# A change to a kernel

A Trainium2 kernel in raw Bass. Each change is traced through the code before it is run; then its result is given, and at the end why.

## The inputs

From the reference program:

~~~python
kernel_name = 'mk_gnn_resnorm_d1_gnn_r32_82b123'
~~~

The reference program's inputs, by name, type and shape:

~~~text
x: float32 [50000, 160]
src: int32 [50000]
dst: int32 [50000]
edge_attr_4: float32 [50000, 4]
edge_attr_8: float32 [50000, 8]
node_vec1: float32 [50000, 1]
L0_gnn_sc_w0: float32 [64, 64]
L0_gnn_sc_w1: float32 [32, 32]
L0_gnn_lin1_w0: float32 [64, 64]
L0_gnn_lin1_w1: float32 [32, 32]
L0_gnn_fc_w1: float32 [8, 64]
L0_gnn_fc_w2: float32 [64, 192]
L0_gnn_lin2_w0: float32 [96, 64]
L0_gnn_lin2_w1: float32 [96, 32]
L0_gnn_lin3_w: float32 [96, 1]
~~~

## The kernel

This version passes the check below. Parts that the changes do not touch are left out, as marked.

~~~python
import concourse.bass as bass
from concourse import mybir
from contextlib import ExitStack
import math
import numpy as np
P = 128
NS, NV, MU = 64, 96, 32
ROW = NS + NV
ROWA = ROW + 1
NW = 2 * NS + 2 * MU
EDGE_S = 8
OUTW = ROWA + MU
G = 4
SPARE = 8
RING = 48
X_RING = 48
GATHER_SEMS = 16
AHEAD = 60
TAIL = 10
HANDED = 2.0 ** -8
SLOTS = 4
CHUNK = 4
ROUNDS = 2
ZEROING = 3
BATCH = 7
LOADED = 3
STAGED = 4
Y_RING = 18
FETCHED = (150, 221, 292, 363)
LOAD_REGS = 16
EPS = 1e-5
NEIGHBORS = 16.0
CONSTANTS = {
    "ident": (P, P), "weight": (P, 2 * P), "fc_w1": (2 * EDGE_S, 2 * NS), "fc_w2": (P, NW), "lin1_a": (P, ROW),
    "lin1_b": (NS, 2 * NS), "lin2_a": (P, NS + 1 + MU), "lin2_b": (P, OUTW), "sc_a": (P, ROW), "sc_b": (P, 2 * NS),
}
def batches_of(groups, first, last):
    sizes = first + [BATCH] * ((groups - sum(first) - sum(last)) // BATCH) + last
    starts = [sum(sizes[:b]) for b in range(len(sizes))]
    return list(zip(starts, sizes))
def wait(eng, sem, count):
    if count > 0:
        eng.wait_ge(sem, count)
def gnn_program(nc, edge_tiles, xa, x_odd, x_last, src, src_rows, dst, dst_rows, ea4, ea8t, constants, acc, out):
    fp32, i32, u16 = mybir.dt.float32, mybir.dt.int32, mybir.dt.uint16
    ALU, ACT = mybir.AluOpType, mybir.ActivationFunctionType
    NT = dst.shape[1]
    NPAIR = NT // 2
    NG = NT // G
    NODES = NT * P
    BATCHES = batches_of(NG, [2, BATCH - 2], [])
    NB = len(BATCHES)
    LOAD_OF = [(b, i) for b, (_, count) in enumerate(BATCHES) for i in range(count)]
    STATS = batches_of(NG, [], [4, BATCH - 4])
    NK = len(STATS)
    STAT_OF = [(k, i) for k, (_, count) in enumerate(STATS) for i in range(count)]
    TAIL_FIRST, TAIL_MIDDLE, TAIL_LAST = (STATS[NK - k][0] for k in (3, 2, 1))
    def after(k):
        g, count = STATS[k]
        return g + count
    def batch_rows(t, b):
        g, count = BATCHES[b]
        return t[g * G * P:(g + count) * G * P, :].rearrange("(p j) c -> p j c", p=P)
    def x_slot(pair):
        return (pair - NPAIR) % X_RING
    def group_rows(t, s):
        b, i = LOAD_OF[s]
        return batch_rows(t, b)[:, i * G:(i + 1) * G, :]
    def gathered_up_to(pair):
        return 16 * sum(n < edge_tiles and n not in FETCHED
                        for g in range(pair % GATHER_SEMS, pair + 1, GATHER_SEMS) for n in (2 * g, 2 * g + 1))
    def wait_gathered(eng, pair):
        eng.wait_ge(gathered[pair % GATHER_SEMS], gathered_up_to(pair))
        for i, n in enumerate(FETCHED):
            if n // 2 == pair:
                eng.wait_ge(fetched[i % 2], (i // 2 + 1) * P * 16)
    def wait_x(eng, b):
        eng.wait_ge(xn_in[b % LOADED], 16 * (BATCHES[b % LOADED][1] + b // LOADED))
    ZEROS = acc.shape[0] // (SPARE * P)
    acc_z = acc.rearrange("(c p k) r -> c p (k r)", p=P, k=SPARE)
    with ExitStack() as ctx:
        def sb(name, shape, dt=fp32):
            return ctx.enter_context(nc.sbuf_tensor(name, shape, dt))
        def ps(name):
            return ctx.enter_context(nc.psum_tensor(name, [P, 512], fp32))
        def sem(name):
            return ctx.enter_context(nc.semaphore(name))
        constants_sb = sb("constants_sb", [P, constants.shape[1]])
        views, column = [], 0
        for rows, columns in CONSTANTS.values():
            views.append(constants_sb[0:rows, column:column + columns])
            column += columns
        ident_sb, weight_sb, fc_w1_sb, fc_w2_sb, lin1_a_sb, lin1_b_sb, lin2_a_sb, lin2_b_sb, sc_a_sb, sc_b_sb = views
        half_pi = sb("half_pi", [P, 1])
        back = sb("back", [P, 2])
        dst_f = sb("dst_f", [P, NT])
        spare_row = sb("spare_row", [P, NT], i32)
        to_spare = sb("to_spare", [P, NT])
        ea4_sb = sb("ea4_sb", [P, NT, 4])
        src_sb = sb("src_sb", [P, NT], i32)
        row_sb = sb("row_sb", [P, NT], i32)
        dst_i = row_sb
        is_last = sb("is_last", [P, NT])
        dstrow_sb = sb("dstrow_sb", [P, ROUNDS, 2 * CHUNK + 1, P], u16)
        CS_COLUMNS = LOADED * BATCH * G * ROWA
        shared = sb("shared", [P, CS_COLUMNS + Y_RING * G * ROW])
        cs_sb = shared[:, 0:CS_COLUMNS].rearrange("p (b j c) -> p b j c", b=LOADED, c=ROWA)
        y_sb = shared[:, CS_COLUMNS:CS_COLUMNS + Y_RING * G * ROW].rearrange("p (s j c) -> p s j c", s=Y_RING, c=ROW)
        at = 0
        def edge(columns):
            nonlocal at
            at += columns
            return shared[:, at - columns:at]
        comb_sb = edge(RING * 2 * ROWA).rearrange("p (s j c) -> p s j c", s=RING, j=2)
        feat_sb = edge(SLOTS * 2 * OUTW).rearrange("p (s j c) -> p s j c", s=SLOTS, j=2)
        xt_sb = edge(2 * 3 * P).rearrange("p (s c) -> p s c", s=2)
        h_sb = edge(2 * P).rearrange("p (s c) -> p s c", s=2)
        f_sb = edge(2 * 2 * ROW).rearrange("p (s j c) -> p s j c", s=2, j=2)
        q_sb = edge(SLOTS * 2 * 4).rearrange("p (s j c) -> p s j c", s=SLOTS, j=2)
        tm_sb = edge(2 * 3 * MU).rearrange("p (j d c) -> p j d c", j=2, d=3)
        ts_sb = edge(2 * MU).rearrange("p (j c) -> p j c", j=2)
        pa_sb = edge(2 * 2 * P).rearrange("p (s j c) -> p s j c", s=2, j=2)
        pb_sb = edge(2 * 2 * P).rearrange("p (s j c) -> p s j c", s=2, j=2)
        pt_sb = edge(2 * 4 * P).rearrange("p (s c) -> p s c", s=2)
        vq_sb = edge(2 * MU * 3).rearrange("p (j c d) -> p j c d", j=2, d=3)
# ... lines 126 to 129 left out
        XL_COLUMNS = LOADED * BATCH * G * (ROW - P)
# ... lines 131 to 137 left out
        NJ = BATCH * G
        angles = sb("angles", [P, 3, NJ])
        turns = sb("turns", [P, BATCH, G + 1])
        reduced = sb("reduced", [P, BATCH, G + 1])
        red = sb("red", [P, 2, NJ])
        redabs = sb("redabs", [P, NJ])
        trig = sb("trig", [P, 2, 2, NJ])
        trig_a = sb("trig_a", [P, 2, 2, NJ])
        stats = sb("stats", [P, 2, NJ, 9])
        mdiff = sb("mdiff", [P, NJ])
        mdiff2 = sb("mdiff2", [P, BATCH, G + 1])
        msum = sb("msum", [P, BATCH, G + 1])
        newton = sb("newton", [P, 2, 4, NJ])
        centred = sb("centred", [P, BATCH, G + 1])
        factors = sb("factors", [P, 2, 2, BATCH, G + 1])
        factors2 = sb("factors2", [P, 2, BATCH, G + 1])
        rstd_mean = sb("rstd_mean", [P, STAGED, 2, NJ])
        shift = sb("shift", [P, STAGED, NJ])
        XTZ, FPT, OC, W = (ctx.enter_context(nc.psum_tensor(n, [P, 2, 512], fp32)) for n in ("XTZ", "FPT", "OC", "W"))
        XT, Z, F, PT, OUT, COMB = XTZ[:, 0, :], XTZ[:, 1, :], FPT[:, 0, :], FPT[:, 1, :], OC[:, 0, :], OC[:, 1, :]
        xnt_banks = (XTZ, FPT)
        sc_banks = (W, OC)
        consts = sem("consts")
        idx_in = sem("idx_in")
        zeroed_tile = sem("zeroed_tile")
        acc_zeroed = [sem(f"acc_zeroed{s}") for s in range(ZEROING)]
        prep = sem("prep")
        weights_scaled = sem("weights_scaled")
        gathered = [sem(f"gathered{s}") for s in range(GATHER_SEMS)]
        fetched = [sem(f"fetched{s}") for s in range(2)]
        src_in = sem("src_in")
        e8_in = [sem(f"e8_in{s}") for s in range(ROUNDS)]
        dstrow_in = [sem(f"dstrow_in{s}") for s in range(ROUNDS)]
        scattered = [sem(f"scattered{j}") for j in range(2)]
        xt_ready, z_ready, f_ready, w_ready = sem("xt_ready"), sem("z_ready"), sem("f_ready"), sem("w_ready")
        prodt_ready, out_ready, comb_ready = sem("prodt_ready"), sem("out_ready"), sem("comb_ready")
        h_done, xt_copied, f_copied, pt_copied = sem("h_done"), sem("xt_copied"), sem("f_copied"), sem("pt_copied")
        out_copied, comb_copied = sem("out_copied"), sem("comb_copied")
        q_done, prod_done, feat_done = sem("q_done"), sem("prod_done"), sem("feat_done")
        row_done = sem("row_done")
        tm_done, ts_done, vq_done, same_done, spare_done = (sem(n) for n in ("tm_done", "ts_done", "vq_done", "same_done", "spare_done"))
        last_done = sem("last_done")
        xn_in = [sem(f"xn_in{s}") for s in range(LOADED)]
        xl_in = [sem(f"xl_in{s}") for s in range(LOADED)]
        acc_in = [sem(f"acc_in{s}") for s in range(LOADED)]
        stored = [sem(f"stored{s}") for s in range(Y_RING)]
        xnt_ready, xnt_copied, sc_ready = sem("xnt_ready"), sem("xnt_copied"), sem("sc_ready")
        multiplied, angled, red_done, abs_done, trig_done, triga_done = (
            sem(n) for n in ("multiplied", "angled", "red_done", "abs_done", "trig_done", "triga_done"))
        times_sine, x_added, y_done, stats_done = sem("times_sine"), sem("x_added"), sem("y_done"), sem("stats_done")
        moments, root_done, mean_done, shift_done = (
            sem(n) for n in ("moments", "root_done", "mean_done", "shift_done"))
        norm_done, norm_pool, norm_dve = sem("norm_done"), sem("norm_pool"), sem("norm_dve")
        chain = sem("chain")
        block = ctx.enter_context(nc.Block())
        @block.sync
        def _(sp):
            sp.dma_start(src_sb[:, :], src).then_inc(src_in, 16)
            sp.dma_start(constants_sb[:, :], constants).then_inc(consts, 16)
            sp.wait_ge(zeroed_tile, 1)
            for c in range(ZEROS):
                wait(sp, acc_zeroed[c % ZEROING], c // ZEROING * 16)
                sp.dma_start(acc_z[c, :, :], zeros[:, :]).then_inc(acc_zeroed[c % ZEROING], 16)
            for z in range(ZEROING):
                sp.wait_ge(acc_zeroed[z], 16 * len(range(z, ZEROS, ZEROING)))
            def fetch(i):
                n = FETCHED[i]
                g, j = n // 2, n % 2
                sp.wait_ge(xt_ready, g - X_RING + 1)
                sp.wait_ge(q_done, g - X_RING + 1)
                for first in range(0, P, LOAD_REGS):
                    rows = nc.values_load_multi_w_load_instructions(
                        src_rows[i:i + 1, first:first + LOAD_REGS], engines=[mybir.EngineType.SP],
                        min_val=0, max_val=NODES - 1, skip_runtime_bounds_check_because="an edge's source is a node of the graph")[1]
                    for r, row in enumerate(rows):
                        p = first + r
                        sp.dma_start(x_sb[p:p + 1, x_slot(g), j * ROWA:(j + 1) * ROWA], (xa, x_odd)[j][bass.ds(row, 1), :]
                                     ).then_inc(fetched[i % 2], 16)
            for i in range(len(FETCHED)):
                fetch(i)
            def ring_free(columns):
                pairs = min(NPAIR, NPAIR - X_RING + -(-columns // (2 * ROWA)))
                sp.wait_ge(xt_ready, pairs)
                sp.wait_ge(q_done, pairs)
            def load_x_last(b):
                g, count = BATCHES[b]
                if b < LOADED:
                    ring_free((b + 1) * BATCH * G * (ROW - P))
                else:
                    over, groups = BATCHES[b - LOADED]
                    sp.wait_ge(xnt_ready, over + groups)
                sp.dma_start(xl_sb[:, b % LOADED, 0:count * P], batch_rows(x_last, b).rearrange("p j c -> p (j c)")
                             ).then_inc(xl_in[b % LOADED], 16)
            def load_x(b):
                g, count = BATCHES[b]
                if b < LOADED:
                    for i in range(count):
                        ring_free(XL_COLUMNS + (b * BATCH + i + 1) * G * ROWA)
                        sp.dma_start(xn_sb[:, b, i * G:(i + 1) * G, :], batch_rows(xa, b)[:, i * G:(i + 1) * G, :]
                                     ).then_inc(xn_in[b], 16)
                else:
                    over, groups = BATCHES[b - LOADED]
                    sp.wait_ge(x_added, over + groups)
                    sp.wait_ge(xnt_ready, over + groups)
                    sp.wait_ge(triga_done, b - LOADED + 1)
                    sp.dma_start(xn_sb[:, b % LOADED, 0:count * G, :], batch_rows(xa, b)).then_inc(xn_in[b % LOADED], 16)
            def load_acc(b):
                g, count = BATCHES[b]
                if b >= LOADED:
                    over, groups = BATCHES[b - LOADED]
                    sp.wait_ge(y_done, over + groups)
                sp.dma_start(cs_sb[:, b % LOADED, 0:count * G, :], batch_rows(acc, b)).then_inc(acc_in[b % LOADED], 16)
            def store(s):
                sp.wait_ge(norm_done, s + 1)
                if s >= TAIL_FIRST:
                    sp.wait_ge(norm_pool, s + 1 - TAIL_FIRST)
                if s >= TAIL_MIDDLE:
                    sp.wait_ge(norm_dve, s + 1 - TAIL_MIDDLE)
                sp.dma_start(group_rows(out, s), y_sb[:, s % Y_RING, :, :]).then_inc(stored[s % Y_RING], 16)
# ... lines 257 to 260 left out
            for j in range(2):
                sp.wait_ge(scattered[j], 16 * len(range(j, edge_tiles, 2)))
            sp.wait_ge(comb_copied, NT)
            for b in range(LOADED):
                load_acc(b)
            stores = 0
            for b in range(LOADED, NB):
# ... lines 268 to 271 left out
                while stores < g - BATCH - 5:
                    store(stores)
                    stores += 1
            for s in range(stores, NG):
                if s != NG - 2:
                    store(s)
            for s in range(Y_RING):
                sp.wait_ge(stored[s], 16 * len(range(s, NG, Y_RING)))
        @block.gpsimd
        def _(pool):
            pool.memset(zeros[:, :], 0.0).then_inc(zeroed_tile, 1)
            pool.memset(half_pi[:, :], math.pi / 2).then_inc(prep, 1)
            pool.memset(back[:, :], 1.0 / HANDED).then_inc(prep, 1)
            pool.iota(spare_row[:, :], pattern=[[0, NPAIR], [P, 2]], base=NODES, channel_multiplier=1).then_inc(prep, 1)
            def gather(n):
                g, j = n // 2, n % 2
                sem_at, slot = g % GATHER_SEMS, x_slot(g)
                if j == 0 or n - 1 in FETCHED:
                    if g >= X_RING:
                        pool.wait_ge(xt_ready, g - X_RING + 1)
                        pool.wait_ge(q_done, g - X_RING + 1)
                    if g >= GATHER_SEMS:
                        pool.wait_ge(gathered[sem_at], gathered_up_to(g - GATHER_SEMS))
                pool.indirect_dma_start(
                    out=x_sb[:, slot, j * ROWA:(j + 1) * ROWA], out_offset=None, in_=(xa, x_odd)[j],
                    in_offset=bass.IndirectOffsetOnAxis(ap=src_sb[:, n:n + 1], axis=0),
                ).then_inc(gathered[sem_at], 16)
            def scatter(t):
                k, j = t // 2, t % 2
                if j == 0:
                    pool.wait_ge(row_done, k + 1)
                pool.wait_ge(comb_copied, t + 1)
                if k > 0:
                    pool.wait_ge(scattered[j], 16 * k)
                pool.indirect_dma_start(
                    out=acc, out_offset=bass.IndirectOffsetOnAxis(ap=row_sb[:, t:t + 1], axis=0),
                    in_=comb_sb[:, k % RING, j, :], in_offset=None, compute_op=ALU.add,
                ).then_inc(scattered[j], 16)
            pool.wait_ge(src_in, 16)
            own = [n for n in range(edge_tiles) if n not in FETCHED]
            for n in own[:2 * AHEAD]:
                gather(n)
            for z in range(ZEROING):
                pool.wait_ge(acc_zeroed[z], 16 * len(range(z, ZEROS, ZEROING)))
            left, over = len(own) - 2 * AHEAD, NT - 2 * TAIL
            for t in range(0, NT, 2):
                if t < over:
                    for n in range(t * left // over, (t + 2) * left // over):
                        gather(own[2 * AHEAD + n])
                for u in range(t, min(t + 2, edge_tiles)):
                    scatter(u)
            def multiply_angle(b):
                g, count = BATCHES[b]
                n, slot = count * G, b % LOADED
                pool.wait_ge(acc_in[slot], (b // LOADED + 1) * 16)
                wait_x(pool, b)
                if b:
                    pool.wait_ge(red_done, b)
                pool.tensor_tensor(out=angles[:, 0, 0:n], in0=cs_sb[:, slot, 0:n, ROW], in1=xn_sb[:, slot, 0:n, 0],
                                   op=ALU.mult).then_inc(multiplied, 1)
            def scale_trig(b):
                n = BATCHES[b][1] * G
                pool.wait_ge(trig_done, b + 1)
                if b >= 2:
                    over, groups = BATCHES[b - 2]
                    pool.wait_ge(y_done, over + groups)
                    pool.wait_ge(times_sine, over + groups)
                attr = xn_sb[:, b % LOADED, 0:n, 0]
                for h in range(2):
                    last = pool.tensor_tensor(out=trig_a[:, b % 2, h, 0:n], in0=trig[:, b % 2, h, 0:n], in1=attr, op=ALU.mult)
                last.then_inc(triga_done, 1)
            def conv_times_sine(g):
                b, i = LOAD_OF[g]
                rows = slice(i * G, (i + 1) * G)
                if i == 0:
                    pool.wait_ge(triga_done, b + 1)
                cs = cs_sb[:, b % LOADED, rows, 0:ROW]
                sine = trig_a[:, b % 2, 1, rows].rearrange("p (g o) -> p g o", o=1).to_broadcast([P, G, ROW])
                pool.tensor_tensor(out=cs, in0=cs, in1=sine, op=ALU.mult).then_inc(times_sine, 1)
            def add_x(g):
                b, i = LOAD_OF[g]
                rows = slice(i * G, (i + 1) * G)
                cs = cs_sb[:, b % LOADED, rows, 0:ROW]
                pool.wait_ge(times_sine, g + 1)
                pool.tensor_tensor(out=cs, in0=cs, in1=xn_sb[:, b % LOADED, rows, 1:ROWA], op=ALU.add).then_inc(x_added, 1)
            def normalize_tail(g):
                k, i = STAT_OF[g]
                pool.wait_ge(shift_done, k + 1)
                for j in (2, 3) if g < TAIL_MIDDLE else (2,) if g < TAIL_LAST else (1,):
                    n, y = i * G + j, y_sb[:, g % Y_RING, j, :]
                    last = pool.tensor_scalar(y, y, rstd_mean[:, k % STAGED, 0, n:n + 1], shift[:, k % STAGED, n:n + 1],
                                              ALU.mult, ALU.add)
                last.then_inc(norm_pool, 1)
            multiply_angle(0)
            scale_trig(0)
            conv_times_sine(0)
            multiply_angle(1)
            for g in range(NG):
                b, i = LOAD_OF[g]
                if g + 1 < NG:
                    if LOAD_OF[g + 1][1] == 0:
                        scale_trig(b + 1)
                    conv_times_sine(g + 1)
                add_x(g)
                if i == 1 and 1 <= b < NB - 1:
                    multiply_angle(b + 1)
            for g in range(TAIL_FIRST, NG):
                normalize_tail(g)
        @block.tensor
        def _(pe):
            pe.wait_ge(consts, 16)
            pe.wait_ge(weights_scaled, 1)
            def combine(t):
                e, j = t // 2, t % 2
                if j == 0:
                    pe.wait_ge(feat_done, e + 1)
                    pe.wait_ge(same_done, e + 1)
                wait(pe, comb_copied, t)
                out_rows = COMB[:, j * ROWA:(j + 1) * ROWA]
                last = nc.tensor.matmul(out_rows, same_sb[:, e % SLOTS, j, 0:P], feat_sb[:, e % SLOTS, j, 0:ROWA],
                                        start=True, stop=t == 0)
                if t > 0:
                    b, i = (t - 1) // 2, (t - 1) % 2
                    last = nc.tensor.matmul(out_rows, same_sb[:, b % SLOTS, i, P:2 * P], comb_sb[:, b % RING, i, :],
                                            start=False, stop=True)
                last.then_inc(comb_ready, 1)
            for k in range(-1, NPAIR + 4):
                e, d, c, a = k - 4, k - 2, k - 1, k + 1
                if 0 <= e < NPAIR:
                    combine(2 * e)
                if 0 <= d < NPAIR:
                    pe.wait_ge(pt_copied, d + 1)
                    wait(pe, out_copied, d)
                    for j in range(2):
                        o = j * OUTW
                        nc.tensor.matmul(OUT[:, o:o + OUTW], pt_sb[:, d % 2, (2 + j) * P:(3 + j) * P],
                                         lin2_b_sb[:, :], start=True, stop=False)
                        last = nc.tensor.matmul(OUT[:, o + NV:o + OUTW], pt_sb[:, d % 2, j * P:(j + 1) * P],
                                                lin2_a_sb[:, :], start=False, stop=True)
                    last.then_inc(out_ready, 1)
                if 0 <= e < NPAIR:
                    combine(2 * e + 1)
                if 0 <= c < NPAIR:
                    pe.wait_ge(prod_done, c + 1)
                    wait(pe, pt_copied, c)
                    for j in range(2):
                        nc.tensor.transpose(PT[:, j * P:(j + 1) * P], pa_sb[:, c % 2, j, :], ident_sb[:, :])
                    for j in range(2):
                        last = nc.tensor.transpose(PT[:, (2 + j) * P:(3 + j) * P], pb_sb[:, c % 2, j, :], ident_sb[:, :])
                    last.then_inc(prodt_ready, 1)
                if 0 <= k < NPAIR:
                    pe.wait_ge(xt_copied, k + 1)
                    wait(pe, f_copied, k)
                    wait(pe, tm_done, k)
                    for j in range(2):
                        nc.tensor.matmul(F[:, j * ROW:(j + 1) * ROW], xt_sb[:, k % 2, j * P:(j + 1) * P],
                                         lin1_a_sb[:, :], start=j == 0, stop=False)
                    last = nc.tensor.matmul(F[:, 0:2 * ROW].rearrange("p (j c) -> p j c", j=2)[:, :, 0:NS],
                                            xt_sb[0:NS, k % 2, 2 * P:3 * P],
                                            lin1_b_sb[:, :].rearrange("p (j c) -> p j c", j=2), start=False, stop=True)
                    last.then_inc(f_ready, 1)
                    pe.wait_ge(h_done, k + 1)
                    wait(pe, prod_done, k)
                    for j in range(2):
                        last = nc.tensor.matmul(W[:, j, 0:NW], h_sb[j * NS:(j + 1) * NS, k % 2, :],
                                                fc_w2_sb[j * NS:(j + 1) * NS, :], start=True, stop=True)
                    last.then_inc(w_ready, 1)
                if a < NPAIR:
                    chunk = a // CHUNK
# ... lines 441 to 446 left out
                    for b, column in enumerate((1, ROWA + ROW - P, 1 + P)):
                        last = nc.tensor.transpose(XT[:, b * P:(b + 1) * P], x_sb[:, x_slot(a), column:column + P],
                                                   ident_sb[:, :])
                    last.then_inc(xt_ready, 1)
            pe.wait_ge(xt_copied, NPAIR)
            pe.wait_ge(pt_copied, NPAIR)
            pe.wait_ge(prod_done, NPAIR)
            pe.wait_ge(comb_copied, NT)
            def transposes(g, b, i):
                if i == 0:
                    wait_x(pe, b)
                    pe.wait_ge(xl_in[b % LOADED], (b // LOADED + 1) * 16)
                if g >= 2:
                    pe.wait_ge(xnt_copied, g - 1)
                bank = xnt_banks[g % 2]
                for j in range(G):
                    nc.tensor.transpose(bank[:, 0, j * P:(j + 1) * P], xn_sb[:, b % LOADED, i * G + j, 1:1 + P], ident_sb[:, :])
                nc.tensor.transpose(bank[:, 1, 0:P], xl_sb[:, b % LOADED, i * P:(i + 1) * P], ident_sb[:, :]).then_inc(xnt_ready, 1)
            def self_connection(g):
# ... lines 466 to 473 left out
                for h in range(2):
                    r = h * NS
                    last = nc.tensor.matmul(banks[:, h, 0:2 * ROW].rearrange("p (j c) -> p j c", j=2)[:, :, NV:ROW],
                                            xnt[r:r + NS, G * P:(G + 1) * P],
                                            sc_b_sb[r:r + NS, :].rearrange("p (j c) -> p j c", j=2),
                                            start=False, stop=True)
                last.then_inc(sc_ready, 1)
            for b in range(NB):
                g, count = BATCHES[b]
                for i in range(count):
                    transposes(g + i, b, i)
                    if g + i >= 1:
                        self_connection(g + i - 1)
            self_connection(NG - 1)
        @block.scalar
        def _(act):
            act.dma_start(dst_i[:, :], dst).then_inc(idx_in, 16)
            act.dma_start(ea4_sb[:, :, :], ea4).then_inc(idx_in, 16)
            def load_scalars(c):
                wait(act, z_ready, (c - ROUNDS + 1) * CHUNK)
                act.dma_start(e8_sb[:, c % ROUNDS, :, :], ea8t[c * CHUNK:(c + 1) * CHUNK, :, :].rearrange("k r e -> r k e")
                              ).then_inc(e8_in[c % ROUNDS], 16)
            def load_rows(c):
                wait(act, same_done, (c - ROUNDS + 1) * CHUNK)
                rows = dst_rows[2 * c * CHUNK:2 * (c + 1) * CHUNK + 1, :].rearrange("(o j) e -> o j e", o=1)
                act.dma_start(dstrow_sb[:, c % ROUNDS, :, :], rows.to_broadcast([P, 2 * CHUNK + 1, P])
                              ).then_inc(dstrow_in[c % ROUNDS], 16)
            def copy_combined(t):
                e, j = t // 2, t % 2
                act.wait_ge(comb_ready, t + 1)
                if j == 0:
                    act.wait_ge(last_done, e + 1)
                if e >= RING:
                    act.wait_ge(scattered[j], 16 * (e - RING + 1))
                nc.scalar.activation(comb_sb[:, e % RING, j, :], COMB[:, j * ROWA:(j + 1) * ROWA], ACT.Copy,
                                     scale=is_last[:, t:t + 1]).then_inc(comb_copied, 1)
            CHUNKS = NPAIR // CHUNK
            for c in range(ROUNDS):
                load_scalars(c)
                load_rows(c)
            for k in range(-1, NPAIR + 4):
# ... lines 515 to 517 left out
                if 0 <= d < NPAIR:
                    act.wait_ge(out_ready, d + 1)
                    wait(act, comb_ready, 2 * (d - SLOTS + 1))
                    nc.scalar.copy(feat_sb[:, d % SLOTS, :, :], OUT[:, 0:2 * OUTW].rearrange("p (j c) -> p j c", j=2)
                                   ).then_inc(out_copied, 1)
                if 0 <= e < NPAIR:
                    copy_combined(2 * e + 1)
                    if (e + 1) % CHUNK == 0 and (e + 1) // CHUNK + 1 < CHUNKS and (e + 1) // CHUNK + 1 >= ROUNDS:
                        load_rows((e + 1) // CHUNK + 1)
                if 0 <= c < NPAIR:
                    act.wait_ge(prodt_ready, c + 1)
                    wait(act, out_ready, c - 1)
                    nc.scalar.copy(pt_sb[:, c % 2, :], PT[:, :]).then_inc(pt_copied, 1)
                if 0 <= k < NPAIR:
                    act.wait_ge(f_ready, k + 1)
                    wait(act, prod_done, k - 1)
                    nc.scalar.copy(f_sb[:, k % 2, :, :], F[:, 0:2 * ROW].rearrange("p (j c) -> p j c", j=2)
                                   ).then_inc(f_copied, 1)
                if a < NPAIR:
                    act.wait_ge(z_ready, a + 1)
                    wait(act, w_ready, a - 1)
                    nc.scalar.activation(h_sb[:, a % 2, :], Z[:, 0:P], ACT.Silu, scale=1.0 / math.sqrt(8.0)
                                         ).then_inc(h_done, 1)
                    act.wait_ge(xt_ready, a + 1)
                    nc.scalar.copy(xt_sb[:, a % 2, :], XT[:, 0:3 * P]).then_inc(xt_copied, 1)
                    if (a + 1) % CHUNK == 0 and (a + 1) // CHUNK + 1 < CHUNKS and (a + 1) // CHUNK + 1 >= ROUNDS:
                        load_scalars((a + 1) // CHUNK + 1)
            act.wait_ge(prep, 3)
            def copy_transposed(g):
                act.wait_ge(xnt_ready, g + 1)
                if g >= 2:
                    act.wait_ge(sc_ready, g - 1)
                nc.scalar.copy(xnt_sb[:, g % 2, :], xnt_banks[g % 2][:, :, :].rearrange("p h c -> p (h c)")[:, 0:(G + 1) * P]
                               ).then_inc(xnt_copied, 1)
            def sines(b):
                n = BATCHES[b][1] * G
                act.wait_ge(red_done, b + 1)
                if b >= 2:
                    act.wait_ge(triga_done, b - 1)
                nc.scalar.activation(redabs[:, 0:n], red[:, b % 2, 0:n], ACT.Abs).then_inc(abs_done, 1)
                nc.scalar.activation(trig[:, b % 2, 1, 0:n], red[:, b % 2, 0:n], ACT.Sin)
                act.wait_ge(abs_done, b + 1)
                nc.scalar.activation(trig[:, b % 2, 0, 0:n], redabs[:, 0:n], ACT.Sin,
                                     bias=half_pi[:, :], scale=-1.0).then_inc(trig_done, 1)
            def normalize(s):
                k, i = STAT_OF[s]
                act.wait_ge(shift_done, k + 1)
                y = y_sb[:, s % Y_RING, :, :]
                for j in range(G if s < TAIL_FIRST else 2 if s < TAIL_LAST else 1):
                    n = i * G + j
                    last = nc.scalar.activation(y[:, j, :], y[:, j, :], ACT.Identity, bias=shift[:, k % STAGED, n:n + 1],
                                                scale=rstd_mean[:, k % STAGED, 0, n:n + 1])
                last.then_inc(norm_done, 1)
            copy_transposed(0)
            for b in range(2):
                sines(b)
            normalized, ready = 0, 0
            for g in range(NG):
                b, i = LOAD_OF[g]
                if g + 1 < NG:
                    copy_transposed(g + 1)
                for k in range(NK):
                    if g == after(k) + 5:
                        ready = after(k)
                if normalized < ready:
                    normalize(normalized)
                    normalized += 1
                if i == min(4, BATCHES[b][1] - 2) and 1 <= b < NB - 1:
                    sines(b + 1)
            while normalized < NG:
                normalize(normalized)
                normalized += 1
            s = NG - 2
            act.wait_ge(norm_done, s + 1)
            act.wait_ge(norm_pool, s + 1 - TAIL_FIRST)
            act.wait_ge(norm_dve, s + 1 - TAIL_MIDDLE)
            act.dma_start(group_rows(out, s), y_sb[:, s % Y_RING, :, :]).then_inc(stored[s % Y_RING], 16)
        @block.vector
        def _(dve):
            dve.wait_ge(consts, 16)
            s64, s32 = 1.0 / math.sqrt(NS), 1.0 / math.sqrt(MU)
            s96 = 1.0 / math.sqrt(NS + MU) / math.sqrt(NEIGHBORS)
            for w, s in ((fc_w2_sb, s64), (lin1_a_sb[0:NV, :], s32), (lin1_a_sb[NV:P, :], s64), (lin1_b_sb, s64), (sc_a_sb[0:NV, :], s32), (sc_a_sb[NV:P, :], s64), (sc_b_sb, s64),
                         (lin2_a_sb, s96 * HANDED), (lin2_b_sb, s96 * HANDED)):
                last = nc.vector.tensor_scalar(w[:, :], w[:, :], s, None, ALU.mult)
            last.then_inc(chain, 1)
            dve.wait_ge(chain, 1)
            nc.vector.tensor_scalar(lin2_a_sb[0:NS, NS:NS + 1], lin2_a_sb[0:NS, NS:NS + 1], 0.1, None, ALU.mult)
            nc.vector.tensor_scalar(lin2_b_sb[NV:P, :], lin2_b_sb[NV:P, :], 1.0 / math.sqrt(3.0), None,
                                    ALU.mult).then_inc(chain, 1)
            dve.wait_ge(chain, 2)
            nc.vector.tensor_scalar(lin2_b_sb[NV:P, ROW:ROWA], lin2_b_sb[NV:P, ROW:ROWA], 0.1, None,
                                    ALU.mult).then_inc(weights_scaled, 1)
            dve.wait_ge(idx_in, 32)
            nc.vector.tensor_copy(dst_f[:, :], dst_i[:, :]).then_inc(chain, 1)
            dve.wait_ge(chain, 3)
            dve.wait_ge(prep, 3)
            nc.vector.tensor_tensor(to_spare[:, :], spare_row[:, :], dst_f[:, :], ALU.subtract).then_inc(chain, 1)
            dve.wait_ge(chain, 4)
            for k in range(NPAIR + 3):
                d = k - 3
                if d >= 0:
                    o = feat_sb[:, d % SLOTS, :, :]
                    dve.wait_ge(out_copied, d + 1)
                    nc.vector.tensor_tensor(
                        vq_sb[:, :, :, :],
                        o[:, :, ROWA:OUTW].rearrange("p j (c o) -> p j c o", o=1).to_broadcast([P, 2, MU, 3]),
                        q_sb[:, d % SLOTS, :, 1:4].rearrange("p j (o c) -> p j o c", o=1).to_broadcast([P, 2, MU, 3]),
                        ALU.mult).then_inc(vq_done, 1)
                    chunk = d // CHUNK
# ... lines 628 to 630 left out
                    for j in range(2):
                        r = d % CHUNK * 2 + j
                        last = nc.vector.scalar_tensor_tensor(
                            same_sb[:, d % SLOTS, j, :], dstrow_sb[:, chunk % ROUNDS, r:r + 2, :].rearrange("p b e -> p (b e)"),
                            dst_f[:, 2 * d + j:2 * d + j + 1], weight_sb[:, :], ALU.is_equal, ALU.mult,
                            accum_out=later_cnt[:, d % 2, j:j + 1])
                    last.then_inc(same_done, 1)
                    dve.wait_ge(vq_done, d + 1)
                    nc.vector.tensor_tensor(o[:, :, 0:NV], o[:, :, 0:NV],
# ... lines 640 to 688 left out
            MAGIC = 1.5 * 2.0 ** 23
            PI = 3.1415925
            ANGLE_LINKS, MOMENT_LINKS = 4, 15
            X = mybir.AxisListType.X
            def by_group(t, count):
                return t[:, 0:count * G].rearrange("p (i j) -> p i j", j=G)
            def twice(t, count):
                return t.rearrange("p i (j o) -> p i j o", o=1).to_broadcast([P, count, G, 2])
            def angle(b):
                count = BATCHES[b][1]
# ... lines 699 to 790 left out
            def mean_shift(k):
                n = STATS[k][1] * G
                dve.wait_ge(root_done, k + 1)
                dve.wait_ge(mean_done, k + 1)
                if k >= STAGED:
                    dve.wait_ge(norm_done, after(k - STAGED))
                nc.vector.tensor_reduce(shift[:, k % STAGED, 0:n], rstd_mean[:, k % STAGED, :, 0:n].rearrange("p r n -> p n r"),
                                        X, ALU.mult).then_inc(shift_done, 1)
            def y_tile(g, j):
                b, i = LOAD_OF[g]
                n = i * G + j
                if j == 0:
                    dve.wait_ge(sc_ready, g + 1)
                    dve.wait_ge(x_added, g + 1)
                    if i == 0:
                        dve.wait_ge(triga_done, b + 1)
                    if g >= Y_RING:
                        dve.wait_ge(stored[g % Y_RING], g // Y_RING * 16)
                tile = nc.vector.scalar_tensor_tensor(
                    y_sb[:, g % Y_RING, j, :], sc_banks[g % 2][:, j // 2, j % 2 * ROW:(j % 2 + 1) * ROW],
                    trig_a[:, b % 2, 0, n:n + 1], cs_sb[:, b % LOADED, n, 0:ROW], ALU.mult, ALU.add)
                if j == G - 1:
                    tile.then_inc(y_done, 1)
            def stats_tile(g, j):
                k, i = STAT_OF[g]
                if j == 0:
                    dve.wait_ge(y_done, g + 1)
                tile = nc.vector.bn_stats(stats[:, k % 2, i * G + j, 0:6], y_sb[:, g % Y_RING, j, :])
                if j == G - 1:
                    tile.then_inc(stats_done, 1)
            def normalize_tail(g, tiles):
                k, i = STAT_OF[g]
                dve.wait_ge(shift_done, k + 1)
                for j in tiles:
                    n = i * G + j
                    y = y_sb[:, g % Y_RING, j, :]
                    last = nc.vector.tensor_scalar(y, y, rstd_mean[:, k % STAGED, 0, n:n + 1], shift[:, k % STAGED, n:n + 1],
                                                   ALU.mult, ALU.add)
                last.then_inc(norm_dve, 1)
            for b in range(2):
                for _ in angle(b):
                    pass
            ahead, behind = iter(()), iter(())
            for g in range(NG + 1):
                if g < NG:
                    b, i = LOAD_OF[g]
                    if i == 2 and 1 <= b < NB - 1:
                        ahead = angle(b + 1)
# ... lines 839 to 841 left out
                for j in range(G):
                    if g < NG:
                        y_tile(g, j)
                    next(behind, None)
# ... lines 846 to 860 left out
            mean_shift(NK - 1)
            for g in range(TAIL_MIDDLE, NG):
                normalize_tail(g, (3,) if g < TAIL_LAST else (2, 3))
def layouts(x, src, dst, edge_attr_4, edge_attr_8, node_vec1, sc_w0, sc_w1, lin1_w0, lin1_w1, fc_w1,
            fc_w2, lin2_w0, lin2_w1, lin3_w, tiles, edge_tiles):
# ... lines 866 to 870 left out
    def by_tile(values, fill):
        padded = np.full((P * edge_tiles,) + values.shape[1:], fill, values.dtype)
        padded[:e] = values
        whole = np.full((P, tiles) + values.shape[1:], fill, values.dtype)
        whole[:, :edge_tiles] = padded.reshape((P, edge_tiles) + values.shape[1:])
        return whole
    src_p, dst_p = by_tile(src.astype(np.int32), 0), by_tile(dst.astype(np.int32), n)
    ea4, ea8 = by_tile(edge_attr_4, 0), by_tile(edge_attr_8, 0)
    def by_component(w, rows_grouped, cols_grouped):
        u, c = w.shape
        m = np.zeros((u, 3, c, 3), f32)
        for d in range(3):
            m[:, d, :, d] = w
        if rows_grouped:
            m = m.transpose(1, 0, 2, 3).reshape(3 * u, c, 3)
        else:
            m = m.reshape(3 * u, c, 3)
        if cols_grouped:
            m = m.transpose(0, 2, 1)
        return np.ascontiguousarray(m.reshape(3 * u, 3 * c))
    lin2_a = np.zeros((P, NS + 1 + MU), f32)
    lin2_a[:NS, :NS] = lin2_w0[:NS]
# ... lines 893 to 904 left out
    def two_tiles(w):
        m = np.zeros((2 * w.shape[0], 2 * w.shape[1]), f32)
        m[:w.shape[0], :w.shape[1]] = m[w.shape[0]:, w.shape[1]:] = w
        return m
    order = np.arange(P)
    values = {
# ... lines 911 to 921 left out
    constants = np.concatenate([np.pad(values[name], ((0, P - shape[0]), (0, 0)))
                                for name, shape in CONSTANTS.items()], axis=1)
    return {
        "xa": xa,
        "x_odd": np.concatenate([xa[:, 1 + P:], xa[:, 1:1 + P], xa[:, :1]], axis=1),
# ... lines 927 to 936 left out
def kernel(x, src, dst, edge_attr_4, edge_attr_8, node_vec1, L0_gnn_sc_w0, L0_gnn_sc_w1, L0_gnn_lin1_w0,
# ... lines 938 to 947 left out
    args = {k: nc.dram_tensor(k, a.shape, mybir.dt.from_np(a.dtype), kind="ExternalInput").ap()
            for k, a in arrays.items()}
    args["acc"] = nc.dram_tensor("acc", [(tiles + SPARE) * P, ROWA], mybir.dt.float32, kind="Internal").ap()
    args["out"] = nc.dram_tensor("out", [tiles * P, ROW], mybir.dt.float32, kind="ExternalOutput").ap()
    gnn_program(nc, edge_tiles, **args)
    r = run_bass_kernel_spmd(nc, [arrays], core_ids=[0])
    got = r.results[0]["out"][:n]
    return np.concatenate([got[:, NV:], got[:, :NV]], axis=1)
~~~

## The check

Each version is built for the chip and then run in the instruction-level simulator with its race detector on. The run must end, and the outputs must be finite and agree with the reference within bounds. A version can fail by a data race, a semaphore race, a deadlock, NaN or inf, wrong values, a read of memory that it has not written, or a refusal by the build. The simulator fills memory that was never written with NaN and refuses most reads of bytes that still belong to an earlier tile.

## Change 1, to the kernel above

~~~diff
--- before.py
+++ after.py
@@ -28,6 +28,7 @@
 Y_RING = 18
 FETCHED = (150, 221, 292, 363)
 LOAD_REGS = 16
+SCALED_BY_ACT = range(3, 20, 2)
 EPS = 1e-5
 NEIGHBORS = 16.0
 CONSTANTS = {
@@ -74,6 +75,8 @@
         for i, n in enumerate(FETCHED):
             if n // 2 == pair:
                 eng.wait_ge(fetched[i % 2], (i // 2 + 1) * P * 16)
+    def pool_scaled(groups):
+        return groups - len([g for g in SCALED_BY_ACT if g < groups])
     def wait_x(eng, b):
         eng.wait_ge(xn_in[b % LOADED], 16 * (BATCHES[b % LOADED][1] + b // LOADED))
     ZEROS = acc.shape[0] // (SPARE * P)
@@ -185,6 +188,7 @@
         multiplied, angled, red_done, abs_done, trig_done, triga_done = (
             sem(n) for n in ("multiplied", "angled", "red_done", "abs_done", "trig_done", "triga_done"))
         times_sine, x_added, y_done, stats_done = sem("times_sine"), sem("x_added"), sem("y_done"), sem("stats_done")
+        act_times_sine = sem("act_times_sine")
         moments, root_done, mean_done, shift_done = (
             sem(n) for n in ("moments", "root_done", "mean_done", "shift_done"))
         norm_done, norm_pool, norm_dve = sem("norm_done"), sem("norm_pool"), sem("norm_dve")
@@ -335,7 +339,7 @@
                 if b >= 2:
                     over, groups = BATCHES[b - 2]
                     pool.wait_ge(y_done, over + groups)
-                    pool.wait_ge(times_sine, over + groups)
+                    pool.wait_ge(times_sine, pool_scaled(over + groups))
                 attr = xn_sb[:, b % LOADED, 0:n, 0]
                 for h in range(2):
                     last = pool.tensor_tensor(out=trig_a[:, b % 2, h, 0:n], in0=trig[:, b % 2, h, 0:n], in1=attr, op=ALU.mult)
@@ -352,7 +356,10 @@
                 b, i = LOAD_OF[g]
                 rows = slice(i * G, (i + 1) * G)
                 cs = cs_sb[:, b % LOADED, rows, 0:ROW]
-                pool.wait_ge(times_sine, g + 1)
+                if g in SCALED_BY_ACT:
+                    pool.wait_ge(act_times_sine, SCALED_BY_ACT.index(g) + 1)
+                else:
+                    pool.wait_ge(times_sine, pool_scaled(g + 1))
                 pool.tensor_tensor(out=cs, in0=cs, in1=xn_sb[:, b % LOADED, rows, 1:ROWA], op=ALU.add).then_inc(x_added, 1)
             def normalize_tail(g):
                 k, i = STAT_OF[g]
@@ -365,13 +372,16 @@
             multiply_angle(0)
             scale_trig(0)
             conv_times_sine(0)
+            add_x(0)
             multiply_angle(1)
-            for g in range(NG):
+            conv_times_sine(1)
+            for g in range(1, NG):
                 b, i = LOAD_OF[g]
                 if g + 1 < NG:
                     if LOAD_OF[g + 1][1] == 0:
                         scale_trig(b + 1)
-                    conv_times_sine(g + 1)
+                    if g + 1 not in SCALED_BY_ACT:
+                        conv_times_sine(g + 1)
                 add_x(g)
                 if i == 1 and 1 <= b < NB - 1:
                     multiply_angle(b + 1)
@@ -568,14 +578,24 @@
                     last = nc.scalar.activation(y[:, j, :], y[:, j, :], ACT.Identity, bias=shift[:, k % STAGED, n:n + 1],
                                                 scale=rstd_mean[:, k % STAGED, 0, n:n + 1])
                 last.then_inc(norm_done, 1)
-            copy_transposed(0)
+            def conv_times_sine(g):
+                b, i = LOAD_OF[g]
+                act.wait_ge(triga_done, b + 1)
+                for n in range(i * G, (i + 1) * G):
+                    cs = cs_sb[:, b % LOADED, n, 0:ROW]
+                    last = nc.scalar.activation(cs, cs, ACT.Copy, scale=trig_a[:, b % 2, 1, n:n + 1])
+                last.then_inc(act_times_sine, 1)
+            for g in range(3):
+                copy_transposed(g)
             for b in range(2):
                 sines(b)
             normalized, ready = 0, 0
             for g in range(NG):
                 b, i = LOAD_OF[g]
-                if g + 1 < NG:
+                if 3 <= g + 1 < NG:
                     copy_transposed(g + 1)
+                if 2 * g + 3 in SCALED_BY_ACT:
+                    conv_times_sine(2 * g + 3)
                 for k in range(NK):
                     if g == after(k) + 5:
                         ready = after(k)
~~~

### Trace

1. The hunks in order.
 - `SCALED_BY_ACT = range(3, 20, 2)`: groups 3, 5, 7, 9, 11, 13, 15, 17, 19, nine in all.
 - `pool_scaled(groups)`: how many groups below a bound still have their sine multiply on gpsimd.
 - New semaphore `act_times_sine`.
 - `scale_trig`: the `times_sine` threshold becomes `pool_scaled(over + groups)`.
 - `add_x`: waits on `act_times_sine` for the nine groups, else on `times_sine` with the reduced count. Buffer `cs_sb`.
 - gpsimd driver: `add_x(0)` moves ahead of `multiply_angle(1)`, `conv_times_sine(1)` is hoisted, the loop starts at 1, and the nine groups' multiplies are skipped.
 - scalar: a new `conv_times_sine` writes `cs_sb` in place and reads `trig_a`. Three `copy_transposed` calls precede `sines`, the loop copies only from group 3, and `conv_times_sine(2 * g + 3)` is issued at trip g.

2. Batch numbers first. `batches_of(NG, [2, BATCH - 2], [])` gives sizes 2, 5, 7, 7, ... Batch 0 holds groups 0-1, batch 1 groups 2-6, batch 2 groups 7-13, batch 3 groups 14-20. `LOAD_OF[3]` is (1, 1), `LOAD_OF[5]` is (1, 3), `LOAD_OF[7]` is (2, 0).

3. Do the `times_sine` counts match what gpsimd now increments? Its multiplies run for 0, 1, 2, 4, 6, 8, ..., 18, then 20, 21 and onward. `add_x(0)` waits for `pool_scaled(1)` = 1, `add_x(1)` for 2, `add_x(2)` for 3. `add_x(4)` waits for 5 - 1 = 4, met by groups 0, 1, 2, 4. `add_x(20)` waits for 21 - 9 = 12, and the multiplies up to 20 number 0, 1, 2 plus the evens 4 to 20, that is 3 + 9 = 12. The counts agree.

4. Is any gpsimd multiply lost or doubled by the moved lines? Group 0 and group 1 are issued before the loop. Trip g=1 issues `scale_trig(1)`, since `LOAD_OF[2][1]` is 0, then group 2. Trip 2 skips group 3 and trip 3 issues group 4. Each group is scaled exactly once, by one engine or the other. `scale_trig(1)` still precedes the first multiply of batch 1.

5. Can the early copies on scalar block? `copy_transposed(2)` waits `xnt_ready` >= 3 and `sc_ready` >= 1. The tensor engine issues `transposes(0)`, `transposes(1)`, `self_connection(0)`, `transposes(2)`. The last of these waits `xnt_copied` >= 1, given by `copy_transposed(0)`. The first lines of `self_connection` are left out. Groups 0 and 1 are the first users of the two `sc_banks`, and nothing printed makes group 0 need a sine. On the printed lines the three copies complete, and `sines(0)` and `sines(1)` follow.

6. `sines(0)` needs `red_done` 1 and `sines(1)` needs 2. The vector engine runs `angle(0)` and `angle(1)` before its main loop; the body of `angle` is partly left out. `multiply_angle(1)` waits only `acc_in`, `xn_in` and `red_done` >= 1. Moving `add_x(0)` ahead of it adds only the wait for `times_sine` >= 1, already issued on the same queue. After both `sines`, `trig_done` is 2.

7. Scalar trip g=0: `2 * g + 3` is 3, so `conv_times_sine(3)` is issued with `act.wait_ge(triga_done, 2)`. gpsimd reaches `scale_trig(1)` at its trip 1, and that waits `trig_done` >= 2, already supplied. The wait passes. The accesses are ordered as well: `triga_done` 2 comes after `multiply_angle(1)` waited for `acc_in[1]`, so the load of `cs_sb[:, 1]` has landed, and `trig_a[:, 1, 1, n]` is written. The reader, `add_x(3)`, waits `act_times_sine` >= 1. Operands: an in-place SBUF ACTIVATE with a `[128, 1]` scale over 160 columns, the same form as `copy_combined`. That is legal.

8. Scalar trip g=1: no copy, since g + 1 = 2 is below 3, and group 2 was copied earlier. `conv_times_sine(5)` belongs to batch 1 and waits `triga_done` >= 2, which is met. `act_times_sine` becomes 2.

9. Scalar trip g=2: `copy_transposed(3)`, then `2 * g + 3` = 7, which is in the range. Group 7 is in batch 2, so the wait is `act.wait_ge(triga_done, 3)`. Who supplies the third increment, and does it need scalar? `triga_done` is incremented by `last.then_inc(triga_done, 1)` in `scale_trig`, once per batch. `scale_trig(2)` is issued at gpsimd trip g=6, where `LOAD_OF[7][1] == 0`, and it opens with `pool.wait_ge(trig_done, b + 1)`, that is 3.

10. Who gives `trig_done` 3? Only `sines(2)`, on scalar, through its second Sin ACTIVATE. It is issued by `if i == min(4, BATCHES[b][1] - 2) and 1 <= b < NB - 1`. For batch 1 the count is 5, so min(4, 3) = 3 and the trip is g = 2 + 3 = 5. Trip 5 comes after trip 2 in the scalar program. The ScalarE queue is strict FIFO in the Trainium skill's page on PSUM, and a wait standing ahead of `sines(2)` in that stream holds it back.

11. Could gpsimd get past this another way? Its trips 2 to 5 run with `act_times_sine` 1 and 2 available: `add_x(2)`, group 4, `add_x(3)`, `multiply_angle(2)`, `add_x(4)`, group 6, `add_x(5)`. If the other engines keep up, it reaches trip 6 and stops at `trig_done` >= 3. If it stops sooner, `triga_done` is still 2. The cycle is scalar `conv_times_sine(7)` -> `triga_done` 3 -> gpsimd `scale_trig(2)` -> `trig_done` 3 -> scalar `sines(2)`, queued behind the first wait. No timing opens it.

12. Is an unseen line able to break the cycle? The scalar and gpsimd code of this phase is printed in full, and `sines(2)` has one call site. The old waits ask for exactly b + 1 of `triga_done`, in `y_tile` and in the removed form of the multiply, so one increment per batch is the full count.

13. Does a race come earlier? Before trip 2 the new writers touch only groups 3 and 5 of `cs_sb`, each ordered by `triga_done` before and `act_times_sine` after. `y_tile` waits `x_added`, which follows both. `xnt_sb` slot 0 is reused by `copy_transposed(2)` behind `sc_ready` >= 1. `act_times_sine` has one incrementing engine, in order. Nothing printed fails sooner.

14. Weighing: the counts, operands and data ordering of the new split hold. The lookahead of `2 * g + 3` outruns the batch pipeline: at trip 2 it asks for batch 2's scaled sines, three trips before scalar issues the sines they come from. This is certain on every schedule. The forecast is that scalar and gpsimd stop for ever, scalar on `triga_done` 3, with the other engines stalling behind them.

Verdict before the run: it deadlocks (chance of passing: 2 in 100).

### Result

The version deadlocked.

~~~text
DeadlockException: Deadlock detected!
simulate(): machine quiescent with 9 timeline(s) still parked — deadlock:
  Core 0: ACT waits for PL, PL waits for ACT.
  Core 0: ACT is stuck at I-21636 (Activation, kernel.py:586): triga_done (Sem191) is 2 and must be >= 3. PL I-8125 (TensorTensor, kernel.py:345) would add 1, but comes 2 instructions after I-8123, where PL is stuck; 12 more instructions would add to it.
  Core 0: PL is stuck at I-8123 (EventSemaphore, just before kernel.py:345): trig_done (Sem190) is 2 and must be >= 3. ACT I-21669 (Activation, kernel.py:570) would add 1, but comes 25 instructions after I-21636, where ACT is stuck; 12 more instructions would add to it.
  Core 0: DVE is stuck at I-28112 (EventSemaphore, just before kernel.py:829): sc_ready (Sem185) is 4 and must be >= 5. PE I-16075 (Matmult, kernel.py:486) would add 1, but comes 6 instructions after I-16069, where PE is stuck; 93 more instructions would add to it.
  Core 0: SP is stuck at I-3972 (EventSemaphore, just before kernel.py:247): x_added (Sem193) is 6 and must be >= 7. PL I-8127 (TensorTensor, kernel.py:363) would add 1, but comes 3 instructions after I-8123, where PL is stuck; 91 more instructions would add to it.
  Core 0: PE is stuck at I-16069 (EventSemaphore, just before kernel.py:482): xnt_copied (Sem184) is 4 and must be 
~~~

## Trying a fix

Steps 9 and 10 found it: ACT's `triga_done` 2 of 3 is `conv_times_sine(7)`; PL's `trig_done` 2 of 3 awaits `sines(2)` behind it. The repair issues group g + 1 at trip g. Group 8, first on gpsimd in batch 2, also lost its `triga_done` wait.

~~~diff
--- before.py
+++ after.py
@@ -348,5 +348,5 @@
                 b, i = LOAD_OF[g]
                 rows = slice(i * G, (i + 1) * G)
-                if i == 0:
+                if i < 2:
                     pool.wait_ge(triga_done, b + 1)
                 cs = cs_sb[:, b % LOADED, rows, 0:ROW]
@@ -595,6 +595,6 @@
                 if 3 <= g + 1 < NG:
                     copy_transposed(g + 1)
-                if 2 * g + 3 in SCALED_BY_ACT:
-                    conv_times_sine(2 * g + 3)
+                if g + 1 in SCALED_BY_ACT:
+                    conv_times_sine(g + 1)
                 for k in range(NK):
                     if g == after(k) + 5:
~~~

Groups 7 and 15 now come at trips 6 and 14, after `sines(2)` at trip 5 and `sines(3)` at trip 11. Each multiply stands beside `copy_transposed(g + 1)`, which the vector engine's same group already needs. All nine are still issued in order, so the counts hold. The `i < 2` wait covers group 8's read of `trig_a`. The remaining risk is a wait in the left-out vector lines; it looks small. Chance of passing: 90 in 100.

The patched version passed the check.

The run confirms the patch as a whole; the patched version was not run on a chip. It cures the deadlock and keeps all nine groups on scalar. It gives up the growing lead of `2 * g + 3`: each multiply is now issued one group ahead. The `i < 2` wait was not tested alone, so its need is not proven, and it adds an unneeded wait in batches such as 0 and 4, where the first group on gpsimd has already waited. The try's remark on left-out vector lines is a guess.

## Why change 1 failed

The rule is in-order issue: an engine's wait may rest only on increments that need nothing later in that engine's own queue. It comes from the message's "comes 25 instructions after" and from step 10. Before the change scalar waited on `triga_done` only in `sines(b)`, for a count of b - 1, which batch b - 2 completes.

A chip would hang too (not run): the waits are real semaphore waits, and the Trainium skill's page on hangs lists unsatisfiable waits as a cause.

The trace in hindsight. Steps 9 to 11 decided it, and the message confirms them: `x_added` 6 matches the additions for groups 0 to 5 in step 11.

Step 5 is false in "Groups 0 and 1 are the first users of the two `sc_banks`". `sc_banks = (W, OC)`, and the edge phase already wrote `W[:, j, 0:NW]`, `OUT` and `COMB`. They are the first users only in the node phase, behind waits such as `pe.wait_ge(comb_copied, NT)`. The verdict does not rest on it.

Two smaller slips do not touch the verdict either. Step 7 calls the new ACTIVATE "the same form as `copy_combined`", but that one reads PSUM (`COMB`) and writes `comb_sb`, over `ROWA` = 161 columns; the printed in-place SBUF ACTIVATE is the one in `normalize`. Step 12 speaks of "the removed form of the multiply", but `conv_times_sine` on gpsimd, with its wait for b + 1 of `triga_done`, is still there; only its calls for the nine groups were dropped.

Step 14 says that the data ordering of the split holds, but it passed over one wait. On gpsimd the `triga_done` wait stood under `if i == 0`, and in batch 2 that call was group 7, which moved to scalar. Group 8 then read `trig_a` with only the queue's order after `scale_trig(2)`. The failing run stopped before that point, so no run shows whether the check would refuse it; the patched version has the wait.

Step 5 also leaned on the left-out lines of `self_connection`. The result settles that doubt: `sc_ready` reached 4, so the three early copies completed. The message names no race, in line with step 13.

To carry over. When work is moved to another engine and issued ahead of its consumer, find the trip at which that same queue issues whatever its wait depends on, across every batch boundary. A wait placed before a trip that it depends on deadlocks. Check too whether a call that moved away carried a wait for the calls left behind.
